# Double-buffering the one-hot edge matrices across counting windows, with the raw-weight ring as the second buffer

A Trainium2 kernel in raw Bass, reviewed for correctness before it was run.

## The reference

~~~python
import numpy as np
import jax
import jax.numpy as jnp
def _softmax(x, axis=-1):
    return jax.nn.softmax(x, axis=axis)
def _gelu(x):
    return jax.nn.gelu(x, approximate=True)
def _silu(x):
    return jax.nn.silu(x)
def _sigmoid(x):
    return jax.nn.sigmoid(x)
def _layernorm(x, axis=-1, eps=1e-05):
    m = jnp.mean(x, axis=axis, keepdims=True)
    v = jnp.var(x, axis=axis, keepdims=True)
    return (x - m) / jnp.sqrt(v + eps)
def _scatter_add(tgt, idx, src, axis=0):
    return tgt.at[idx].add(src)
def _segment_sum(src, seg, n):
    return jax.ops.segment_sum(src, seg, n)
kernel_name = 'mk_gnn_resnorm_d2_gnn_r16_efde8f'
def setup_inputs(seed: int=0):
    np.random.seed(seed)
    _w = jnp.asarray
    def _rec_inputs():
        import jax
        import jax.numpy as jnp
        _gk = jax.random.key(seed)
        x = -6.415e-05 + 1 * jax.random.normal(jax.random.fold_in(_gk, 1), (625, 1024), jnp.float32)
        src = jax.random.randint(jax.random.fold_in(_gk, 2), (20000,), 0, 625, jnp.int32)
        dst = jax.random.randint(jax.random.fold_in(_gk, 3), (20000,), 0, 625, jnp.int32)
        _o = jnp.argsort(dst, stable=True)
        src = src[_o]
        dst = dst[_o]
        edge_type_8 = jax.random.randint(jax.random.fold_in(_gk, 13), (20000,), 0, 8, jnp.int32)
        return (x, src, dst, edge_type_8)
    x, src, dst, edge_type_8 = _rec_inputs()
    def _L0_gnn_setup():
        import jax, jax.numpy as jnp
        import numpy as np
        NEG_SLOPE = 0.1
        EPS = 1e-05
        key = jax.random.key(seed)
        k1, k2, k3, k4, k5 = jax.random.split(key, 5)
        N, E, DIN, DOUT = (625, 10000, 1024, 1024)
        x = jax.random.normal(k1, (N, DIN), dtype=jnp.float32)
        W = jax.random.normal(k2, (DIN, DOUT), dtype=jnp.float32) * 0.02
        a = jax.random.normal(k3, (1, 2 * DOUT), dtype=jnp.float32) * 0.02
        src = jax.random.randint(k4, (E,), 0, N, dtype=jnp.int64)
        dst = jax.random.randint(k5, (E,), 0, N, dtype=jnp.int64)
        return {'x': x, 'W': W, 'a': a, 'src': src, 'dst': dst}
    _L0_gnn_all = _L0_gnn_setup()
    _L0_gnn_in = {k: v for k, v in _L0_gnn_all.items() if k in ('W', 'a')}
    del _L0_gnn_all
    def _L1_gnn_setup():
        import jax, jax.numpy as jnp
        import numpy as np
        N, D, R, E = (625, 1024, 8, 5000)
        def _rgcn(x, edge_index, edge_type, weight, root, bias):
            src, dst = (edge_index[0], edge_index[1])
            msgs = x[src]
            out = x @ root + bias
            n = x.shape[0]
            for r in range(weight.shape[0]):
                mask = (edge_type == r).astype(x.dtype)
                sums = jax.ops.segment_sum(msgs * mask[:, None], dst, num_segments=n)
                cnt = jax.ops.segment_sum(mask, dst, num_segments=n)
                mean = sums / jnp.maximum(cnt, 1.0)[:, None]
                out = out + mean @ weight[r]
            return out
        key = jax.random.key(seed)
        ks = jax.random.split(key, 8)
        s = 1.0 / np.sqrt(D)
        x = jax.random.normal(ks[0], (N, D), dtype=jnp.float32)
        edge_index = jax.random.randint(ks[1], (2, E), 0, N, dtype=jnp.int64)
        edge_type = jax.random.randint(ks[2], (E,), 0, R, dtype=jnp.int64)
        weight = jax.random.normal(ks[3], (R, D, D), dtype=jnp.float32) * s
        root = jax.random.normal(ks[4], (D, D), dtype=jnp.float32) * s
        bias = jnp.zeros((D,), dtype=jnp.float32)
        w_gate = jax.random.normal(ks[5], (2 * D, D), dtype=jnp.float32) * (1.0 / np.sqrt(2 * D))
        b_gate = jnp.zeros((D,), dtype=jnp.float32)
        return {'x': x, 'edge_index': edge_index, 'edge_type': edge_type, 'weight': weight, 'root': root, 'bias': bias, 'w_gate': w_gate, 'b_gate': b_gate}
    _L1_gnn_all = _L1_gnn_setup()
    _L1_gnn_in = {k: v for k, v in _L1_gnn_all.items() if k in ('weight', 'root', 'bias', 'w_gate', 'b_gate')}
    del _L1_gnn_all
    return {'x': x, 'src': src, 'dst': dst, 'edge_type_8': edge_type_8, 'L0_gnn_W': _L0_gnn_in['W'], 'L0_gnn_a': _L0_gnn_in['a'], 'L1_gnn_weight': _L1_gnn_in['weight'], 'L1_gnn_root': _L1_gnn_in['root'], 'L1_gnn_bias': _L1_gnn_in['bias'], 'L1_gnn_w_gate': _L1_gnn_in['w_gate'], 'L1_gnn_b_gate': _L1_gnn_in['b_gate']}
def reference(x, src, dst, edge_type_8, L0_gnn_W, L0_gnn_a, L1_gnn_weight, L1_gnn_root, L1_gnn_bias, L1_gnn_w_gate, L1_gnn_b_gate):
    import jax
    import jax.numpy as jnp
    def _L0_gnn_ref(x, W, a, src, dst):
        import jax, jax.numpy as jnp
        import numpy as np
        NEG_SLOPE = 0.1
        EPS = 1e-05
        N = x.shape[0]
        d = W.shape[1]
        h = x @ W
        a_l, a_r = (a[0, :d], a[0, d:])
        al = h @ a_l
        ar = h @ a_r
        e = jnp.exp(-jax.nn.leaky_relu(al[src] + ar[dst], negative_slope=NEG_SLOPE))
        rowsum = jax.ops.segment_sum(e, src, num_segments=N)
        h_prime = jax.ops.segment_sum(e[:, None] * h[dst], src, num_segments=N)
        h_prime = h_prime / (rowsum[:, None] + EPS)
        return jax.nn.elu(h_prime)
    def _L1_gnn_ref(x, edge_index, edge_type, weight, root, bias, w_gate, b_gate):
        import jax, jax.numpy as jnp
        import numpy as np
        N, D, R, E = (625, 1024, 8, 5000)
        def _rgcn(x, edge_index, edge_type, weight, root, bias):
            src, dst = (edge_index[0], edge_index[1])
            msgs = x[src]
            out = x @ root + bias
            n = x.shape[0]
            for r in range(weight.shape[0]):
                mask = (edge_type == r).astype(x.dtype)
                sums = jax.ops.segment_sum(msgs * mask[:, None], dst, num_segments=n)
                cnt = jax.ops.segment_sum(mask, dst, num_segments=n)
                mean = sums / jnp.maximum(cnt, 1.0)[:, None]
                out = out + mean @ weight[r]
            return out
        u = _rgcn(x, edge_index, edge_type, weight, root, bias)
        z = jnp.concatenate([u, x], axis=1) @ w_gate + b_gate
        h = jnp.tanh(u) * z + x * (1.0 - z)
        return h
    edge_index = jnp.stack([src, dst])
    x = _layernorm(x + _L0_gnn_ref(x, L0_gnn_W, L0_gnn_a, src, dst), axis=-1)
    x = _layernorm(x + _L1_gnn_ref(x, edge_index, edge_type_8, L1_gnn_weight, L1_gnn_root, L1_gnn_bias, L1_gnn_w_gate, L1_gnn_b_gate), axis=-1)
    return x
_drawn_inputs = setup_inputs
def setup_inputs(seed=0):
    import zlib
    import numpy as np
    out = dict(_drawn_inputs(seed))
    spreads = {'L1_gnn_bias': (0.0, 0.1), 'L1_gnn_b_gate': (0.0, 0.1)}
    factors = {}
    for name, (base, spread) in spreads.items():
        noise = np.random.default_rng([zlib.crc32(name.encode()), seed]).standard_normal(out[name].shape)
        drawn = base * np.exp(spread * noise) if base else spread * noise
        out[name] = jnp.asarray(drawn.astype(out[name].dtype))
    for name, factor in factors.items():
        out[name] = (out[name] * factor).astype(out[name].dtype)
    return out
~~~

## The kernel before

This version passed the check below.

Parts that the change does not touch are left out, as marked.

~~~python
import concourse.bass as bass
from concourse import mybir
from contextlib import ExitStack
def gat_rgcn_kernel(nc, dst_cols, src_cols, type_cols, dst_units, xT, x, weights, a, bias, b_gate, counts_dram, out):
    f32 = mybir.dt.float32
    f32r = mybir.dt.float32r
    bf16 = mybir.dt.bfloat16
    f16 = mybir.dt.float16
    i32 = mybir.dt.int32
    i16 = mybir.dt.int16
    ALU = mybir.AluOpType
    ACT = mybir.ActivationFunctionType
    X = mybir.AxisListType.X
    ds = bass.ds
    N, D = x.shape
    P = 128
    KT = D // P
    NT = -(-N // P)
    NP = NT * P
    H2 = D // 2
    R = counts_dram.shape[0]
    EPS = 1e-5
    SLOPE = 0.1
    FLT_MAX = 3.4028234e38
    TILES = dst_cols.shape[1]
    BODY = 5
    ALL_TILES = -(-TILES // BODY) * BODY
    STARTS = ALL_TILES - BODY + 1
    LOOP_END = STARTS * (ALL_TILES // BODY)
    SUB = 2
    UNITS = dst_units.shape[0]
    WIN = P // R
    WINDOWS = NP // WIN
    PER = P // WIN
    CODES = NT * R
    SPLIT = NP // 2
    NE = N + N % 2
    NCOL = [(0, 320), (320, NE - 320)]
    PART_S = (NT + 1) // 2
    RING = 4
    RING_A = 3
    STEPS = R + 1
    ITEMS = 1 + 2 * KT
    GB = 3
    SUMS = 2 * KT
    def rows(t):
        return P if t < NT - 1 else N - P * (NT - 1)
    C_dram = nc.dram_tensor("C_dram", (R, NT, P, NP), f32, kind="Internal").ap()
    edges_dram = nc.dram_tensor("edges_dram", (2, NP), f32, kind="Internal").ap()
    ctx = ExitStack()
    with ctx:
        def sem(name):
            return ctx.enter_context(nc.semaphore(name))
        def sb(name, shape, dt, where=ctx):
            return where.enter_context(nc.sbuf_tensor(name, shape, dt))
        M_hi = [sb("M_hi0", [P, KT, NP], f32r)]
        M_lo = [sb("M_lo0", [P, KT, NP], f32r)]
        w_raw = [sb(f"w_raw{b}", [P, H2], f32) for b in range(RING)]
        w_hi = [sb(f"w_hi{b}", [P, H2], f32r) for b in range(RING)]
        w_lo = [sb(f"w_lo{b}", [P, H2], f32r) for b in range(RING)]
        ident_r = sb("ident", [P, P], f32r)
        ones_r = sb("ones_r", [P, P], f32r)
        pick_r = sb("pick_r", [P, 3], f32r)
        eps_col = sb("eps_col", [P, 1], f32)
        alr = sb("alr", [P, 2 * NT], f32)
        rowsum = sb("rowsum", [P, NT], f32)
        mv = sb("mv", [P, NT, 2], f32)
        scale = [sb(f"scale{b}", [P, NT], f32) for b in range(2)]
        rstd = sb("rstd", [P, NT], f32)
        stats = sb("stats", [P, NT, 2, 6], f32)
# ... lines 71 to 80 left out
        spare_col = dots[:, 6:8]
        key = sb("key", [P, ALL_TILES], f32)
        table = sb("table", [P, NP], f16)
        ident = ident_r[:, :].bitcast(f32)
        ones = ones_r[:, :].bitcast(f32)
        pick = pick_r[:, :].bitcast(f32)
        with ExitStack() as first:
            xT_raw = sb("xT_raw", [P, KT, N], f32, first)
            iota_i = sb("iota_i", [P, NP], i32, first)
            h_raw = sb("h_raw", [P, NT, H2], f32, first)
        M1 = sb("M1", [P, 2, KT, NP], f32r)
        M_lo.append(M1[:, 0, :, :])
        M_hi.append(M1[:, 1, :, :])
# ... lines 94 to 96 left out
        with ExitStack() as early:
# ... lines 98 to 102 left out
            with ExitStack() as setup:
# ... lines 104 to 110 left out
                win_edge = sb("win_edge", [P, 2], f32, setup)
                lohi = sb("lohi", [WINDOWS, 8], f32, setup)
                units_i = sb("units_i", [UNITS, SUB * P], i32, setup)
                unit_mm = sb("unit_mm", [UNITS, 2, SUB], f32, setup)
                unit_diag = sb("unit_diag", [UNITS, 2, SUB, UNITS], f32, setup)
                iota_up = sb("iota_up", [P, SUB, UNITS], f32, setup)
                iota_down = sb("iota_down", [P, SUB, UNITS], f32, setup)
                iota_body = sb("iota_body", [P, ALL_TILES // BODY], f32, setup)
                reach = sb("reach", [WINDOWS, 2, SUB * UNITS], f32, setup)
            att16 = sb("att16", [P, RING_A, NP], i16, early)
            hot = sb("hot", [P, BODY * NP], bf16, early)
            all_r = sb("all_r", [P, PART_S * P], f32r, early)
            with ExitStack() as dotting:
                a_bc = sb("a_bc", [P, 2 * D], f32, dotting)
            al_bc = sb("al_bc", [P, NP], f32, early)
            tmp = [sb(f"tmp{b}", [P, NP], f32, early) for b in range(2)]
            diag = tmp[0]
        with ExitStack() as late:
            with ExitStack() as agg:
                C_hi = sb("C_hi", [P, NT, NP], f32r, agg)
                col_sum = sb("col_sum", [P, NP], f32, agg)
                col_parts = sb("col_parts", [P, 2, NP], f32r, agg)
                x1_lo = sb("x1_lo", [P, NT, D], f32r, agg)
            with ExitStack() as elu:
                gt = [sb(f"gt{b}", [P, D], f32, elu) for b in range(2)]
                et = [sb(f"et{b}", [P, D], f32, elu) for b in range(2)]
            xf = sb("xf", [P, NT, D], f32, late)
            last_raw = [sb(f"last_raw{k}", [P, H2], f32, late) for k in range(KT)]
            space2 = sb("space2", [P, NT * D - KT * H2], f32, late)
            u = sb("u", [P, NT, D], f32, late)
            z = sb("z", [P, NT, D], f32, late)
            x1_hi = sb("x1_hi", [P, NT, D], f32r, late)
        edge_rows = table[0:2, :].bitcast(f32)
        g_parts = [m[:, :, :].rearrange("p a b -> p (a b)") for m in (M_hi[0], M_lo[0])]
        def last_w(low, k):
            return g_parts[low][:, k * H2:(k + 1) * H2]
        ps = ctx.enter_context(nc.psum_tensor("ps", [P, 8 * H2], f32))
        def bank(b, p=P, c0=0, c=H2):
            return ps[0:p, b * H2 + c0:b * H2 + c0 + c]
        def pair(b, p=P):
            return ps[0:p, 2 * b * H2:2 * (b + 1) * H2]
        def xw_bank(t):
            return t if t < NT - 1 else 7
        SUM_BANK = 7
        SUM_COLS = [(0, PART_S * P), (PART_S * P, NP)]
        sum_rows = al_bc[0:2, 0:PART_S * P]
        def turn_bank(j, part):
            return 6 if (j, part) == (NT - 1, 1) else 4
        def turn_blocks(part):
            return (0, PART_S) if part == 0 else (PART_S, NT)
        def hp_pair(t):
            return (0, 1, 2, 3, 2)[t]
        def x1T_pair(t):
            return (1, 0, 1, 3, 2)[t]
        ones_set = sem("ones_set")
        eps_set = sem("eps_set")
# ... lines 167 to 173 left out
        w_hi_done = sem("w_hi_done")
        w_lo_done = sem("w_lo_done")
        w_used = sem("w_used")
        pool_consts = sem("pool_consts")
        dve_step = sem("dve_step")
        consts_done = sem("consts_done")
        units_diag_done = sem("units_diag_done")
        units_bcast = sem("units_bcast")
        lohi_done = sem("lohi_done")
        lohi_turned = sem("lohi_turned")
        row_done = sem("row_done")
        oh_done = sem("oh_done")
        built = [sem(f"built{s}") for s in range(BODY)]
        counted = [sem(f"counted{s}") for s in range(BODY)]
        window_counted = sem("window_counted")
        window_copied = sem("window_copied")
        summed = sem("summed")
        summed_read = sem("summed_read")
        turned = sem("turned")
        turned_read = sem("turned_read")
        flushed = [sem(f"flushed{j}") for j in range(NT)]
        xT_hi_done = sem("xT_hi_done")
        xT_lo_done = sem("xT_lo_done")
        u_ready = sem("u_ready")
        u_drained = sem("u_drained")
        h_hi_done = sem("h_hi_done")
# ... lines 200 to 250 left out
        SEG_Z = 2
        SEG_U = 4
        SEG_G = SEG_U + 2 * STEPS
        def chunk_rows(n, k):
            block = n // 2 if n < SEG_Z else STEPS + 2 if n < SEG_U else n // 2 - 1
            return block * D + k * P, (n % 2) * H2
        def used_before(n):
            return n * (KT - 1)
        def filled(n):
            return n * NT + NT
        def last_bank(t):
            return 5 + t if t < GB else t - GB
        Q = H2 // 2
        AHEAD = 5
        SPREAD = 8
        DOTS_AHEAD = 7
        WARM = 8
        TILEWISE = [(k, t) for t in range(NT) for k in range(AHEAD, KT)]
        def items(w):
            return TILEWISE[len(TILEWISE) * w // SPREAD:len(TILEWISE) * (w + 1) // SPREAD] if w < SPREAD else []
        def tile_w(t):
            return [w for w in range(SPREAD) if (KT - 1, t) in items(w)][0]
        DRAINS = [(t, piece) for t in range(NT) for piece in range(3)]
        DRAIN_FROM = tile_w(0) + 1
        def drains(w):
            n = 2 * (w - DRAIN_FROM) - 1
            return DRAINS[max(n, 0):max(n + 2, 0)]
        AL_W = DRAIN_FROM + len(DRAINS) // 2 + 1
        Z_W = AL_W + 1
        E_W, MULT_W = [], []
        for j in range(NT):
            E_W.append(max(AL_W + 2 + 2 * j, MULT_W[j - 2] + 2 if j >= 2 else 0))
            MULT_W.append(max(E_W[j] + 4, PER * j + 14))
        def hp_w(j):
            return MULT_W[j] + 3 if j < NT - 2 else WINDOWS
        TWINS = AL_W + 2
        def window_bank(w):
            return 2 if w >= TWINS and (WINDOWS - w) % 2 == 0 else 5
        def last_in_pair(w):
            return max([v for v in range(w) if window_bank(v) == window_bank(w)], default=-1)
        PE_ENGINE, DVE_ENGINE = mybir.EngineType.PE, mybir.EngineType.DVE
        def window_range(engine, w):
            why = "a start and a count of passes over the edge list, worked out above"
            return nc.values_load(lohi_row[0:1, w:w + 1], engines=(engine,), min_val=0, max_val=LOOP_END - 1,
                                  skip_runtime_bounds_check_because=why)
        block = ctx.enter_context(nc.Block())
        @block.sync
        def _(sp):
            def load_chunk(n, k, at=None, first=False):
                if not first:
                    sp.wait_ge(w_lo_done, 8 * n + k - RING + 1)
                r0, c0 = at or chunk_rows(n, k)
                sp.dma_start(w_raw[k % RING][:, :], weights[ds(r0, P), c0:c0 + H2]).then_inc(raw_here[k % RING], 16)
            def load_ahead(n, last=False):
                for k in range(KT):
                    if k < KT - RING:
                        load_chunk(n, k + RING)
                    elif not last:
                        load_chunk(n + 1, k + RING - KT)
            def flush(j):
                sp.wait_ge(window_copied, PER * (j + 1) + 1)
                for m in range(NT):
                    sp.dma_start(C_dram[:, m, :, j * P:(j + 1) * P].rearrange("r p n -> p r n"),
                                 Cst[j % 2][:, m, :, :].bitcast(f32)).then_inc(flushed[j], 16)
            def load_counts(i):
                sp.dma_start(C_hi[:, :, :].bitcast(f32), C_dram[ds(i, 1), :, :, :].rearrange("o m p n -> p (o m) n"))\
                  .then_inc(c_here, 16)
            for k in range(KT):
                load_chunk(0, k, first=k < RING)
                sp.dma_start(xT_raw[:, k, :], xT[k * P:(k + 1) * P, :]).then_inc(xT_here[k], 16)
                if k == RING - 1:
                    sp.dma_start(units_i[:, :], dst_units).then_inc(edges_here, 16)
                    sp.dma_start(ints[:, 0, :], dst_cols).then_inc(edges_here, 16)
                    sp.dma_start(ints[:, 1, :], src_cols).then_inc(edges_here, 16)
                    sp.dma_start(ints[:, 2, :], type_cols).then_inc(edges_here, 16)
            sp.dma_start(a_bc[:, :], a[0, :].partition_broadcast(P)).then_inc(a_here, 16)
            for k in range(RING):
                load_chunk(1, k)
            load_ahead(1)
            for j in range(NT - 1):
                flush(j)
            for j in range(NT - 1):
                sp.wait_ge(flushed[j], 16 * NT)
            sp.wait_ge(turned, 2 * (NT - 1))
            for t in range(NT):
                even = P if t < NT - 1 else rows(t) // 16 * 16
                sp.dma_start(u[0:even, t, :], x[t * P:t * P + even, :]).then_inc(x_here[t], 16)
                if even < rows(t):
                    sp.dma_start(u[even:rows(t), t, :], x[t * P + even:N, :]).then_inc(x_here[t], 16)
            flush(NT - 1)
            for k in range(RING):
                load_chunk(SEG_Z, k + RING)
            sp.wait_ge(y_sq_done, NT)
            sp.wait_ge(flushed[NT - 1], 16 * NT)
            load_counts(0)
            sp.wait_ge(turned, 2 * NT)
            for t in range(NT):
                sp.dma_start(z[:, t, :], b_gate.partition_broadcast(P)).then_inc(z_here, 16)
            for k in range(RING):
                load_chunk(SEG_Z + 1, k)
            for k in range(RING):
                load_chunk(SEG_Z + 1, k + RING)
            sp.wait_ge(x1T_ready, NT)
            sp.wait_ge(x1_lo_done, NT)
            for t in range(NT):
                sp.dma_start(u[:, t, :], bias.partition_broadcast(P)).then_inc(u_here, 16)
            for k in range(RING):
                load_chunk(SEG_Z + 2, k)
            def step_loads(i, odd, last):
                for h in range(2):
                    n = 2 * i + SEG_U + h
                    for k in range(KT - RING):
                        load_chunk(n, k + RING, at=((i + 1) * D + (k + RING) * P, h * H2))
                    if h == 1:
                        sp.wait_ge(edges_read, i + 1)
                        sp.dma_start(edges_dram[1 - odd, :].rearrange("(b n) -> b n", b=2), edge_rows).then_inc(edges_stored, 16)
                    for k in range(RING):
                        load_chunk(n + 1, k, at=((i + 1 + h) * D + k * P, (1 - h) * H2))
                sp.wait_ge(edges_stored, 16 * i + 16)
                sp.wait_ge(u_drained, 2 * NT * i + NT * (SEG_U + 1))
                sp.dma_start(scale[1 - odd][:, :], edges_dram[1 - odd, :].rearrange("(t p) -> p t", p=P),
                             allow_slow_non_contiguous=True).then_inc(edges_back, 16)
                if not last:
                    sp.wait_ge(g_ready, ITEMS * (i + 1))
# ... lines 375 to 383 left out
            for k in range(KT):
                r0, c0 = chunk_rows(SEG_G + 1, k)
                sp.dma_start(last_raw[k][:, :], weights[ds(r0, P), c0:c0 + H2]).then_inc(last_here[k], 16)
                if k % 2 == 1:
                    load_chunk(SEG_G, RING + k // 2)
# ... lines 389 to 399 left out
        def _(pool):
            pool.iota(iota_i[:, :], pattern=[[1, CODES], [P // 2, WIN]], base=0, channel_multiplier=0).then_inc(pool_consts, 1)
            pool.iota(part_col[:, :], pattern=[[0, 1]], base=0, channel_multiplier=1,
                      allow_small_or_imprecise_dtypes=True).then_inc(pool_consts, 1)
            pool.iota(iota_s[:, :], pattern=[[1, P]], base=0, channel_multiplier=0,
                      allow_small_or_imprecise_dtypes=True).then_inc(pool_consts, 1)
            pool.iota(iota_up[:, :, :], pattern=[[1, SUB], [SUB, UNITS]], base=1, channel_multiplier=0,
                      allow_small_or_imprecise_dtypes=True).then_inc(pool_consts, 1)
            pool.iota(iota_down[:, :, :], pattern=[[-1, SUB], [-SUB, UNITS]], base=1000, channel_multiplier=0,
                      allow_small_or_imprecise_dtypes=True).then_inc(pool_consts, 1)
            pool.iota(iota_body[:, :], pattern=[[BODY, ALL_TILES // BODY]], base=0, channel_multiplier=0,
                      allow_small_or_imprecise_dtypes=True).then_inc(pool_consts, 1)
            def split_chunk(n, k):
                pool.wait_ge(w_hi_done, 8 * n + k + 1)
# ... lines 414 to 419 left out
            def split_ahead(n, last=False):
                for k in range(KT):
                    if k < KT - RING:
                        split_chunk(n, k + RING)
                    elif not last:
                        split_chunk(n + 1, k + RING - KT)
            pool.wait_ge(window_counted, WINDOWS)
            for k in range(RING):
                split_chunk(SEG_Z, k)
# ... lines 429 to 469 left out
        def _(act):
            act.sem_inc(window_copied, 1)
            def split_chunk(n, k, first=False):
                act.wait_ge(raw_here[k % RING], 32 * n + 16 * (k // RING) + 16)
                if not first:
# ... lines 475 to 477 left out
                    else:
                        act.wait_ge(w_used, used_before(m) + j + 1)
                nc.scalar.copy(w_hi[k % RING][:, :], w_raw[k % RING][:, :]).then_inc(w_hi_done, 1)
            def split_ahead(n, last=False):
                for k in range(KT):
# ... lines 483 to 503 left out
            def copy_window(w):
                j, v = divmod(w, PER)
                act.wait_ge(window_counted, w + 1)
                if v == 0 and j >= 2:
                    act.wait_ge(flushed[j - 2], 16 * NT)
                    act.wait_ge(turned, 2 * (j - 1))
                nc.scalar.copy(Cst[j % 2][:, :, :, v * WIN:(v + 1) * WIN].rearrange("p m r d -> p (m r) d")
                               .rearrange("p (b q) d -> p b q d", b=2),
                               ps[:, window_bank(w) * H2:(window_bank(w) + 2) * H2]
                               .rearrange("p (b n) -> p b n", b=2)[:, :, 0:SPLIT]
                               .rearrange("p b (q d) -> p b q d", d=WIN)).then_inc(window_copied, 1)
            def copy_summed(j, part):
                m0, m1 = turn_blocks(part)
# ... lines 517 to 527 left out
                if j >= 2:
                    act.wait_ge(attT_lo_done, j - 1)
                nc.scalar.activation(tmp[j % 2][:, :], al_bc[:, :], ACT.Identity, bias=alr[:, NT + j:NT + j + 1])\
                  .then_inc(sum_done, 1)
            def exp_e(j):
                act.wait_ge(leaky_done, j + 1)
                nc.scalar.activation(tmp[j % 2][:, :], tmp[j % 2][:, :], ACT.Exp, scale=-1.0).then_inc(exp_done, 1)
            def att_high(j):
                act.wait_ge(att_done, j + 1)
                nc.scalar.copy(M_hi[0][:, j, :], tmp[j % 2][:, :]).then_inc(attT_hi_done, 1)
            for w in range(WINDOWS):
                copy_window(w)
                if Z_W <= w < Z_W + RING:
                    split_chunk(SEG_Z, w - Z_W)
                for j in range(NT - 1):
                    for part in range(2):
                        if w == PER * (j + 1) + 2 * part:
                            copy_summed(j, part)
                        if w == PER * (j + 1) + 2 * part + 1:
                            copy_turned(j, part)
                for t in range(NT):
                    if w == tile_w(t):
                        copy_h(1, t)
                if w == AL_W + 2:
                    act.wait_ge(al_ready, 1)
                    nc.scalar.copy(al_bc[:, :].rearrange("p (b n) -> p b n", b=2),
                                   pair(0).rearrange("p (b n) -> p b n", b=2)[:, :, 0:SPLIT]).then_inc(al_copied, 1)
                for j in range(NT):
                    if w == E_W[j]:
                        add_ar(j)
                for j in range(NT):
                    if w == E_W[j] + 2:
                        exp_e(j)
                for j in range(NT - 1):
                    if w == MULT_W[j]:
                        att_high(j)
            for part in range(2):
                copy_summed(NT - 1, part)
            for part in range(2):
                copy_turned(NT - 1, part)
            att_high(NT - 1)
            def exp_relu(t):
                act.wait_ge(hp_ready, t + 1)
                if t == 0:
                    act.wait_ge(rowsum_done, 1)
                if t >= 2:
                    act.wait_ge(y_done, t - 1)
                    act.wait_ge(y_sq_done, t - 1)
                s = rowsum[0:rows(t), t:t + 1]
                nc.scalar.activation(et[t % 2][0:rows(t), :], pair(hp_pair(t), rows(t)), ACT.Exp, scale=s).then_inc(elu_exp, 1)
                nc.scalar.activation(gt[t % 2][0:rows(t), :], pair(hp_pair(t), rows(t)), ACT.Relu, scale=s).then_inc(hp_read, 1)
            def square(t):
                r = slice(0, rows(t))
                act.wait_ge(y_done, t + 1)
# ... lines 582 to 623 left out
            def sums_high(i, odd, half):
                for e in range(half * SUMS // 2, (half + 1) * SUMS // 2):
                    c0, cn = NCOL[e % 2]
                    act.wait_ge(g_ready, ITEMS * i + e + 2)
                    nc.scalar.copy(M_hi[1 - odd][:, e // 2, c0:c0 + cn], bank(5 + (e + 1) % GB, c=cn)).then_inc(sum_hi_done, 1)
            def step_work(i, odd):
                for half in range(2):
# ... lines 631 to 690 left out
        def _(dve):
# ... lines 692 to 720 left out
            def one_hots(c):
                t0, t1 = ALL_TILES * c // KT, ALL_TILES * (c + 1) // KT
                n = t1 - t0
                v.tensor_tensor(oh_s[:, t0 * P:t1 * P].rearrange("p (t a b) -> p t a b", a=P // 2, b=2),
                                iota_s[:, :].rearrange("p (a b) -> p a b", b=2).unsqueeze(1).broadcast_to([P, n, P // 2, 2]),
                                src_h[:, t0:t1, :].unsqueeze(2).broadcast_to([P, n, P // 2, 2]), ALU.is_equal).then_inc(oh_done, 1)
            def lows(k):
                dve.wait_ge(xT_hi_done, k + 1)
# ... lines 729 to 781 left out
            dve.wait_ge(lohi_turned, 1)
            v.tensor_copy(lohi_row[:, :], ps[0:1, 6 * H2:6 * H2 + WINDOWS]).then_inc(row_done, 1)
            dve.wait_ge(row_done, 1)
            def low_h(t):
# ... lines 786 to 812 left out
                v.scalar_tensor_tensor(tmp[j % 2][:, :], tmp[j % 2][:, :], SLOPE, tmp[j % 2][:, :], ALU.mult, ALU.max)\
                 .then_inc(leaky_done, 1)
            def att_mult(j):
                dve.wait_ge(exp_done, j + 1)
                dve.wait_ge(turned_read, 2 * j + 2)
                v.scalar_tensor_tensor(tmp[j % 2][:, :], tmp[j % 2][:, :], FLT_MAX, att16[:, j % RING_A, :], ALU.min, ALU.mult)\
                 .then_inc(att_done, 1)
            def att_low(j):
                dve.wait_ge(attT_hi_done, j + 1)
                v.tensor_tensor(M_lo[0][:, j, :], tmp[j % 2][:, :], M_hi[0][:, j, :].bitcast(f32), ALU.subtract)\
                 .then_inc(attT_lo_done, 1)
            dve.wait_ge(oh_done, KT)
            turn = dve.alloc_register("dve_turn")
            dve.reg_mov(turn, 1)
            tile_at = dve.alloc_register("dve_tile_at")
            def hots(w):
                n = dve.snap(turn, min_val=1, max_val=WINDOWS * ALL_TILES)
                tile = dve.snap(tile_at, min_val=0, max_val=ALL_TILES - BODY)
                for s in range(BODY):
                    dve.wait_ge(counted[s], n)
                    v.tensor_scalar(hot[:, s * NP:(s + 1) * NP], table[:, :], float(WIN * w),
                                    key[:, ds(tile + s, 1)], ALU.add, ALU.is_equal).then_inc(built[s], 1)
                dve.reg_add(turn, turn, 1)
                dve.reg_add(tile_at, tile_at, BODY)
            for w in range(WINDOWS):
                first_pass = window_range(DVE_ENGINE, w)
                dve.reg_mod(tile_at, first_pass, STARTS)
                with dve.Fori(first_pass, LOOP_END, STARTS + BODY):
                    hots(w)
                if w == 0:
                    split_low(1, AHEAD)
                    for t in range(NT):
                        low_h(t)
                    split_low(1, AHEAD + 1)
# ... lines 847 to 855 left out
                for t, piece in drains(w):
                    drain_h(t, piece)
                if w == AL_W:
                    dve.wait_ge(dot_done, 4 * NT)
                    step(v.tensor_tensor(alr[:, :], dots[:, 0:2 * NT], dots[:, 2 * NT:4 * NT], ALU.add))
# ... lines 861 to 929 left out
            for half in range(2):
                for t in range(NT):
                    r, c = slice(0, rows(t)), slice(half * H2, (half + 1) * H2)
                    dve.wait_ge(u_ready, NT * (SEG_Z + half) + t + 1)
                    v.tensor_tensor(z[r, t, c], bank(t, rows(t)), z[r, t, c], ALU.add).then_inc(u_drained, 1)
            dve.wait_ge(u_here, 16 * NT)
# ... lines 936 to 952 left out
            def edge_counts(i):
                dve.wait_ge(g_ready, ITEMS * i + 1)
                v.tensor_scalar(edge_rows, bank(5, 2, c=SPLIT), 1.0, None, ALU.max).then_inc(g_drained, 1)
                dve.wait_ge(g_drained, ITEMS * (i + 1) + 1)
                dve.sem_inc(edges_read, 1)
            def sum_low(i, odd, e):
                c0, cn = NCOL[e % 2]
                dve.wait_ge(sum_hi_done, SUMS * i + e + 1)
                v.tensor_tensor(M_lo[1 - odd][:, e // 2, c0:c0 + cn], bank(5 + (e + 1) % GB, c=cn),
                                M_hi[1 - odd][:, e // 2, c0:c0 + cn].bitcast(f32), ALU.subtract).then_inc(g_drained, 1)
            def step_work(i, odd):
                for half in range(2):
# ... lines 965 to 1025 left out
            for q in range(2):
                gate_quarter(q, NT - 1, q * Q)
            dve.sem_inc(u_drained, 1)
            for t in range(NT - 1):
                r = slice(0, rows(t))
# ... lines 1031 to 1043 left out
            normalized(NT - 2, h_neg_mean[:, NT - 2:NT - 1], ALU.add)
            gate_quarter(3, last_bank(NT - 1) + 1, 0)
            v.bn_aggr(mv[r, NT - 1, :], quarters[r, :, :]).then_inc(var_done, 1)
            dve.wait_ge(std2_done, NT)
            step(v.reciprocal(rstd[r, NT - 1:NT], rstd[r, NT - 1:NT]))
            for half in range(2):
                c = slice(half * H2, (half + 1) * H2)
                v.tensor_scalar(u[r, NT - 1, c], u[r, NT - 1, c], mv[r, NT - 1, 0:1], rstd[r, NT - 1:NT], ALU.subtract, ALU.mult)\
                 .then_inc(y2_done, 1)
        @block.tensor
        def _(pe):
            mm = nc.tensor.matmul
            for s in range(BODY):
                pe.sem_inc(counted[s], 1)
            def product_item(k, t, lhs_hi, lhs_lo, opens, closes_, to=None):
                c = slice(t * P, t * P + rows(t))
                o = bank(t if to is None else to, rows(t))
                mm(o, lhs_hi[:, k, c], w_hi[k % RING][:, :], start=opens, stop=False)
                mm(o, lhs_lo[:, k, c], w_hi[k % RING][:, :], start=False, stop=False)
                last = mm(o, lhs_hi[:, k, c], w_lo[k % RING][:, :], start=False, stop=closes_)
                if closes_:
                    last.then_inc(u_ready, 1)
                elif t == NT - 1:
                    last.then_inc(w_used, 1)
            def xw_item(half, k, t):
                if t == 0:
# ... lines 1070 to 1110 left out
            mm(ps[0:1, 6 * H2:6 * H2 + WINDOWS], lohi[:, 7:8], ident[0:WINDOWS, 0:WINDOWS],
               start=True, stop=True).then_inc(lohi_turned, 1)
            chunk_items(7)
            for k in range(AHEAD):
                for t in range(NT):
                    xw_item(1, k, t)
            def sum_counts(j, part):
                m0, m1 = turn_blocks(part)
                pe.wait_ge(window_copied, PER * (j + 1) + 1)
                if turn_bank(j, part) == 4:
                    pe.wait_ge(turned_read, 2 * j + part)
# ... lines 1122 to 1125 left out
            def turn_sums(j, part):
                m0, m1 = turn_blocks(part)
                pe.wait_ge(summed_read, 2 * j + part + 1)
                for m in range(m1 - m0):
                    last = mm(bank(turn_bank(j, part), c0=m * P, c=P), all_r[:, m * P:(m + 1) * P], ident_r[:, :], start=True, stop=True)
                last.then_inc(turned, 1)
            def att_h(t, d, half):
# ... lines 1133 to 1135 left out
                mm(o, M_lo[0][k, d, c], h_parts[k, 2 * half, d, :], start=False, stop=False)
                return mm(o, M_hi[0][k, d, c], h_parts[k, 2 * half + 1, d, :], start=False, stop=d == NT - 1)
            def row_sums(d):
                k = slice(0, rows(d))
                for m, att in enumerate((M_hi[0], M_lo[0])):
                    for b, (c0, c1) in enumerate(SUM_COLS):
                        last = mm(bank(SUM_BANK, 2, c=c1 - c0), pick_r[k, 1 - b:3 - b], att[k, d, c0:c1],
                                  start=d == 0 and m == 0 and b == 0, stop=d == NT - 1, skip_group_check=True)
                if d == NT - 1:
                    last.then_inc(sum_rows_ready, 1)
            def turn_row_sums():
                pe.wait_ge(sum_rows_read, 1)
                for t in range(NT):
                    b = 0 if t < PART_S else 1
                    c0 = t * P - SUM_COLS[b][0]
                    last = mm(bank(SUM_BANK, c0=t, c=1), sum_rows[:, c0:c0 + P], ident[0:2, b:b + 1], start=True, stop=True)
                last.then_inc(sums_ready, 1)
            pe.wait_ge(row_done, 1)
            pe.wait_ge(oh_done, KT)
            turn = pe.alloc_register("pe_turn")
            pe.reg_mov(turn, 1)
            edge_at = pe.alloc_register("pe_edge_at")
            def counts(w):
                n = pe.snap(turn, min_val=1, max_val=WINDOWS * ALL_TILES)
                edge = pe.snap(edge_at, min_val=0, max_val=(ALL_TILES - BODY) * P)
                for s in range(BODY):
                    pe.wait_ge(built[s], n)
                    for c in range(2):
                        last = mm(bank(window_bank(w) + c, c=SPLIT), oh_s[:, ds(edge + s * P, P)],
                                  hot[:, s * NP + c * SPLIT:s * NP + (c + 1) * SPLIT],
                                  start=False, stop=False, skip_group_check=True)
                    last.then_inc(counted[s], 1)
                pe.reg_add(turn, turn, 1)
                pe.reg_add(edge_at, edge_at, BODY * P)
            for w in range(WINDOWS):
                first_pass = window_range(PE_ENGINE, w)
                pe.reg_mod(edge_at, first_pass, STARTS)
                pe.reg_mul(edge_at, edge_at, P)
                pe.wait_ge(window_copied, last_in_pair(w) + 2)
                if w == TWINS + (WINDOWS - TWINS) % 2:
                    pe.wait_ge(u_drained, 2 * NT + 4)
                for c in range(2):
                    mm(bank(window_bank(w) + c, c=2), zeros[:, :], zeros[:, 0:2], start=True, stop=False, skip_group_check=True)
                with pe.Fori(first_pass, LOOP_END, STARTS + BODY):
                    counts(w)
                mm(bank(window_bank(w) + 1, c=2), zeros[:, :], zeros[:, 0:2], start=False, stop=True, skip_group_check=True)\
                    .then_inc(window_counted, 1)
                for k, t in items(w):
                    xw_item(1, k, t)
                for j in range(NT - 1):
                    for part in range(2):
                        if w == PER * (j + 1) + 2 * part:
                            sum_counts(j, part)
                        if w == PER * (j + 1) + 2 * part + 1:
                            turn_sums(j, part)
                if w == AL_W + 1:
                    pe.wait_ge(diag_done, 1)
                    pe.wait_ge(u_drained, 3 * NT)
                    for c in range(2):
                        last = mm(bank(c, c=SPLIT), ones, diag[:, c * SPLIT:(c + 1) * SPLIT], start=True, stop=True)
                    last.then_inc(al_ready, 1)
                for j in range(NT - 1):
# ... lines 1198 to 1210 left out
            E = NT - 1
            pe.wait_ge(window_copied, WINDOWS)
            for half in range(2):
                att_h(1, 0, half)
# ... lines 1215 to 1231 left out
            for t in range(NT):
# ... lines 1233 to 1247 left out
                if t == 3:
                    pe.wait_ge(hp_read, 2)
                    turn_x1(0)
                    turn_x1(1)
            def product(n, lhs_hi, lhs_lo, before, open_=True, close=True, sums_before=None):
                for k in range(KT):
                    pe.wait_ge(w_lo_done, 8 * n + k + 1)
# ... lines 1255 to 1260 left out
            def z_items(k, tiles):
                pe.wait_ge(w_lo_done, 8 * SEG_Z + k + 1)
                for t in tiles:
                    product_item(k, t, M_hi[0], M_lo[0], k == 0, k == KT - 1)
            pe.wait_ge(u_drained, NT * (SEG_Z + 1))
            pe.wait_ge(x1T_lo_done, 2)
            for k in range(RING):
# ... lines 1268 to 1358 left out
def kernel(**inputs):
# ... lines 1360 to 1389 left out
    args = [nc.dram_tensor(name, v.shape, mybir.dt.from_np(v.dtype), kind="ExternalInput").ap() for name, v in arrays.items()]
    counts = nc.dram_tensor("counts_dram", (relations, -(-n // 128), 128, 128 * -(-n // 128)), mybir.dt.int16, kind="Internal").ap()
    out = nc.dram_tensor("out", (n, d), mybir.dt.float32, kind="ExternalOutput").ap()
# ... lines 1393 to 1395 left out
~~~

## The change

In the edge-counting phase, VectorE builds five one-hot blocks per pass and TensorE multiplies them into PSUM. With one buffer, VectorE cannot begin a new window until TensorE has read the old blocks. The change gives odd windows a second buffer, which is the raw-weight ring seen as bf16, so it costs no SBUF. Each parity gets its own `built`/`counted` semaphores and turn registers. The first gate-weight chunks, which used to enter that ring during the windows, are loaded and split after the last window.

~~~diff
--- before.py
+++ after.py
@@ -54,9 +54,10 @@
         def sb(name, shape, dt, where=ctx):
             return where.enter_context(nc.sbuf_tensor(name, shape, dt))
         M_hi = [sb("M_hi0", [P, KT, NP], f32r)]
         M_lo = [sb("M_lo0", [P, KT, NP], f32r)]
-        w_raw = [sb(f"w_raw{b}", [P, H2], f32) for b in range(RING)]
+        w_ring = sb("w_raw", [P, RING, H2], f32)
+        w_raw = [w_ring[:, b, :] for b in range(RING)]
         w_hi = [sb(f"w_hi{b}", [P, H2], f32r) for b in range(RING)]
         w_lo = [sb(f"w_lo{b}", [P, H2], f32r) for b in range(RING)]
         ident_r = sb("ident", [P, P], f32r)
         ones_r = sb("ones_r", [P, P], f32r)
@@ -139,8 +140,11 @@
             space2 = sb("space2", [P, NT * D - KT * H2], f32, late)
             u = sb("u", [P, NT, D], f32, late)
             z = sb("z", [P, NT, D], f32, late)
             x1_hi = sb("x1_hi", [P, NT, D], f32r, late)
+        hots_in = [hot[:, :], w_ring[:, :, :].rearrange("p b n -> p (b n)").bitcast(bf16)[:, 0:BODY * NP]]
+        def one_hot(w, s, c0=0, c=NP):
+            return hots_in[w % 2][:, s * NP + c0:s * NP + c0 + c]
         edge_rows = table[0:2, :].bitcast(f32)
         g_parts = [m[:, :, :].rearrange("p a b -> p (a b)") for m in (M_hi[0], M_lo[0])]
         def last_w(low, k):
             return g_parts[low][:, k * H2:(k + 1) * H2]
@@ -182,10 +186,10 @@
         lohi_done = sem("lohi_done")
         lohi_turned = sem("lohi_turned")
         row_done = sem("row_done")
         oh_done = sem("oh_done")
-        built = [sem(f"built{s}") for s in range(BODY)]
-        counted = [sem(f"counted{s}") for s in range(BODY)]
+        built = [[sem(f"built{g}_{s}") for s in range(BODY)] for g in range(2)]
+        counted = [[sem(f"counted{g}_{s}") for s in range(BODY)] for g in range(2)]
         window_counted = sem("window_counted")
         window_copied = sem("window_copied")
         summed = sem("summed")
         summed_read = sem("summed_read")
@@ -275,9 +279,8 @@
         def drains(w):
             n = 2 * (w - DRAIN_FROM) - 1
             return DRAINS[max(n, 0):max(n + 2, 0)]
         AL_W = DRAIN_FROM + len(DRAINS) // 2 + 1
-        Z_W = AL_W + 1
         E_W, MULT_W = [], []
         for j in range(NT):
             E_W.append(max(AL_W + 2 + 2 * j, MULT_W[j - 2] + 2 if j >= 2 else 0))
             MULT_W.append(max(E_W[j] + 4, PER * j + 14))
@@ -325,9 +328,9 @@
                     sp.dma_start(ints[:, 2, :], type_cols).then_inc(edges_here, 16)
             sp.dma_start(a_bc[:, :], a[0, :].partition_broadcast(P)).then_inc(a_here, 16)
             for k in range(RING):
                 load_chunk(1, k)
-            load_ahead(1)
+            load_ahead(1, last=True)
             for j in range(NT - 1):
                 flush(j)
             for j in range(NT - 1):
                 sp.wait_ge(flushed[j], 16 * NT)
@@ -336,8 +339,11 @@
                 even = P if t < NT - 1 else rows(t) // 16 * 16
                 sp.dma_start(u[0:even, t, :], x[t * P:t * P + even, :]).then_inc(x_here[t], 16)
                 if even < rows(t):
                     sp.dma_start(u[even:rows(t), t, :], x[t * P + even:N, :]).then_inc(x_here[t], 16)
+            sp.wait_ge(window_copied, WINDOWS + 1)
+            for k in range(RING):
+                load_chunk(SEG_Z, k)
             flush(NT - 1)
             for k in range(RING):
                 load_chunk(SEG_Z, k + RING)
             sp.wait_ge(y_sq_done, NT)
@@ -536,10 +542,8 @@
                 act.wait_ge(att_done, j + 1)
                 nc.scalar.copy(M_hi[0][:, j, :], tmp[j % 2][:, :]).then_inc(attT_hi_done, 1)
             for w in range(WINDOWS):
                 copy_window(w)
-                if Z_W <= w < Z_W + RING:
-                    split_chunk(SEG_Z, w - Z_W)
                 for j in range(NT - 1):
                     for part in range(2):
                         if w == PER * (j + 1) + 2 * part:
                             copy_summed(j, part)
@@ -565,8 +569,10 @@
                 copy_summed(NT - 1, part)
             for part in range(2):
                 copy_turned(NT - 1, part)
             att_high(NT - 1)
+            for k in range(RING):
+                split_chunk(SEG_Z, k)
             def exp_relu(t):
                 act.wait_ge(hp_ready, t + 1)
                 if t == 0:
                     act.wait_ge(rowsum_done, 1)
@@ -821,18 +827,20 @@
                 dve.wait_ge(attT_hi_done, j + 1)
                 v.tensor_tensor(M_lo[0][:, j, :], tmp[j % 2][:, :], M_hi[0][:, j, :].bitcast(f32), ALU.subtract)\
                  .then_inc(attT_lo_done, 1)
             dve.wait_ge(oh_done, KT)
-            turn = dve.alloc_register("dve_turn")
-            dve.reg_mov(turn, 1)
+            turns = [dve.alloc_register(f"dve_turn{g}") for g in range(2)]
+            for turn in turns:
+                dve.reg_mov(turn, 1)
             tile_at = dve.alloc_register("dve_tile_at")
             def hots(w):
+                turn = turns[w % 2]
                 n = dve.snap(turn, min_val=1, max_val=WINDOWS * ALL_TILES)
                 tile = dve.snap(tile_at, min_val=0, max_val=ALL_TILES - BODY)
                 for s in range(BODY):
-                    dve.wait_ge(counted[s], n)
-                    v.tensor_scalar(hot[:, s * NP:(s + 1) * NP], table[:, :], float(WIN * w),
-                                    key[:, ds(tile + s, 1)], ALU.add, ALU.is_equal).then_inc(built[s], 1)
+                    dve.wait_ge(counted[w % 2][s], n)
+                    v.tensor_scalar(one_hot(w, s), table[:, :], float(WIN * w),
+                                    key[:, ds(tile + s, 1)], ALU.add, ALU.is_equal).then_inc(built[w % 2][s], 1)
                 dve.reg_add(turn, turn, 1)
                 dve.reg_add(tile_at, tile_at, BODY)
             for w in range(WINDOWS):
                 first_pass = window_range(DVE_ENGINE, w)
@@ -1052,10 +1060,11 @@
                  .then_inc(y2_done, 1)
         @block.tensor
         def _(pe):
             mm = nc.tensor.matmul
-            for s in range(BODY):
-                pe.sem_inc(counted[s], 1)
+            for g in range(2):
+                for s in range(BODY):
+                    pe.sem_inc(counted[g][s], 1)
             def product_item(k, t, lhs_hi, lhs_lo, opens, closes_, to=None):
                 c = slice(t * P, t * P + rows(t))
                 o = bank(t if to is None else to, rows(t))
                 mm(o, lhs_hi[:, k, c], w_hi[k % RING][:, :], start=opens, stop=False)
@@ -1151,21 +1160,23 @@
                     last = mm(bank(SUM_BANK, c0=t, c=1), sum_rows[:, c0:c0 + P], ident[0:2, b:b + 1], start=True, stop=True)
                 last.then_inc(sums_ready, 1)
             pe.wait_ge(row_done, 1)
             pe.wait_ge(oh_done, KT)
-            turn = pe.alloc_register("pe_turn")
-            pe.reg_mov(turn, 1)
+            turns = [pe.alloc_register(f"pe_turn{g}") for g in range(2)]
+            for turn in turns:
+                pe.reg_mov(turn, 1)
             edge_at = pe.alloc_register("pe_edge_at")
             def counts(w):
+                turn = turns[w % 2]
                 n = pe.snap(turn, min_val=1, max_val=WINDOWS * ALL_TILES)
                 edge = pe.snap(edge_at, min_val=0, max_val=(ALL_TILES - BODY) * P)
                 for s in range(BODY):
-                    pe.wait_ge(built[s], n)
+                    pe.wait_ge(built[w % 2][s], n)
                     for c in range(2):
                         last = mm(bank(window_bank(w) + c, c=SPLIT), oh_s[:, ds(edge + s * P, P)],
-                                  hot[:, s * NP + c * SPLIT:s * NP + (c + 1) * SPLIT],
+                                  one_hot(w, s, c * SPLIT, SPLIT),
                                   start=False, stop=False, skip_group_check=True)
-                    last.then_inc(counted[s], 1)
+                    last.then_inc(counted[w % 2][s], 1)
                 pe.reg_add(turn, turn, 1)
                 pe.reg_add(edge_at, edge_at, BODY * P)
             for w in range(WINDOWS):
                 first_pass = window_range(PE_ENGINE, w)
~~~

## The check

The check is the build for the chip, then a run in the instruction-level simulator with its race detector on. The run must end, and the outputs must be finite and agree with the reference within bounds. The ways it can end:

A. it passes
B. a data race: two accesses to the same memory (SBUF, PSUM or DRAM) that nothing orders, a PSUM bank conflict among them
C. a semaphore race: a wait that different increments can meet, or an increment or clear that is not ordered with a wait and can change what the wait sees
D. deadlock or hang: instructions wait on each other for ever, whether the build finds the cycle, the simulator stops, or the run times out
E. NaN or inf turns up in an output or on the way
F. wrong values: finite, but they differ from the reference by more than the check allows
G. a read of memory that was never written or still holds another tile's data, or an access out of bounds
H. the build refuses the kernel: no space, an operand or instruction that the hardware rules do not allow, or a check of the builder such as low-precision accumulation
I. the chip stops the program with an error

## The review, before the run

**Shapes and views.** The ring is 4 × 512 fp32, or 8192 bytes per partition, which is 4096 bf16. `BODY * NP` is 5 × 640 = 3200, so the view fits. It covers slots 0–2 and the first 64 fp32 columns of slot 3. `w_raw[b]` is now an access pattern instead of a tensor, and every visible use slices it with `[:, :]`, as `M_lo[1]` already does. Block offsets are 1280·s bytes, so they are aligned. SBUF use is unchanged; ten semaphores and one register per engine are added.

**Handshake.** `counted[g][s]` starts at 1 and both turn registers start at 1. On pass i of a parity, VectorE waits `counted >= i`, meaning pass i−1 has been read. TensorE waits `built >= i`. Window 2's first pass therefore waits for window 0's last pass, whatever the run-time trip counts. Both engines take the trip count from the same `lohi_row` entry and select by `w % 2`, so the counts match.

**Ring before window 1 (least trust).** `counted[1][s] >= 1` holds from the start, so `hots(1)` has no wait of its own protecting the old weights. Protection must come from VectorE's program order.
- Segment 1 chunks 4–7 sit in slots 0–3. Each is loaded, copied by ScalarE to `w_hi`, then read by `split_low`.
- ScalarE's window loop holds no segment 1 split, so those copies precede `copy_window(0)`.
- After window 0, VectorE runs `split_low(1, AHEAD)` and `split_low(1, AHEAD + 1)`, which are chunks 5 and 6. Chunk 7 falls in lines not shown.
- If chunk 7 is also split under `w == 0`, its `w_hi_done` wait of 16 orders the DMA and the ScalarE read before `hots(1)`. VectorE's own read precedes the write in its queue.
- If it were split after `hots(1)`, block 4 (bf16 2560–3199) would overwrite slot 3 from 3072 on, giving a race and a bad low part.
- TensorE needs chunks 6 and 7 together in `items(1)`, which favours a split before window 1.

**Ring after the windows.** `load_ahead(1, last=True)` stops at chunk (1,7). SEG_Z chunks 0–3 now follow `sp.wait_ge(window_copied, WINDOWS + 1)`. That is 41: one initial increment plus 40 windows. It passes only after the last `window_counted`, so every one-hot read and write is over. `load_chunk` also waits `w_lo_done` 13–16, already met.

**Load accounting.** Each slot has 4 loads (64) from segments 0 and 1. The SEG_Z wait is 32·2 + 16 = 80, met by the moved load. Each chunk is loaded once and split once, in the old order. The final `flush` wait is also 41, so putting loads before it blocks nothing.

**Deadlock.** ScalarE's moved splits come after `att_high(NT - 1)` and wait for SyncE's loads. SyncE needs earlier flushes, `turned >= 8` and `window_copied`, all produced earlier. GpSimd already waited `window_counted, WINDOWS` before splitting SEG_Z, so its place is unchanged. In the visible code, TensorE first needs SEG_Z lows in `z_items`, after the attention work. No cycle appears.

**Weaker TensorE-to-VectorE ordering.** VectorE may now lead by a window, so a dependency once implied by `counted` could be lost. The visible VectorE work has explicit waits: `exp_done`, `turned_read`, `attT_hi_done`, `dot_done`. `w_lo` reuse is covered through `w_used` and `w_hi_done`. The reverse chain, VectorE through `built` to TensorE and ScalarE, is unchanged.

**PSUM.** Window banks and `window_copied, last_in_pair(w) + 2` are untouched, and VectorE does not write those banks during the windows.

**Numerics.** The same 0/1 bf16 values enter the same matmuls. The later weight splits are unchanged.

**Initialisation.** Every block is fully written before `built` rises.

The remaining doubt is chunk 7 and hidden dependencies in the omitted lines. What is visible is consistent.

Chances: A 0.66, B 0.18, C 0.02, D 0.03, E 0.01, F 0.05, G 0.01, H 0.03, I 0.01.

Forecast: A

## The result

The version failed with a data race.

~~~text
RaceCondition: Single-core race (core 0)
WRITE(w_raw) without proper synchronization with prior op READ(w_raw) which is DVE instruction #88, but this WRITE is only synchronized with DVE instructions through #86.
Prior Instruction I-2062 : DVE TensorTensor wait:S[w_hi_done]>=16 out=[dt.float32r@w_lo3_set:[[512, 128], [1, 512]]] in=[dt.float32@w_raw_set+1536:[[2048, 128], [1, 512]], dt.float32@w_hi3_set:[[512, 128], [1, 512]]] op=AluOpType.subtract  update:S[w_lo_done]++1
Current Instruction I-2107 : DVE TensorScalarPtr out=[dt.bfloat16@w_raw_set+2560:[[4096, 128], [1, 640]]] in=[dt.float16@table_set:[[640, 128], [1, 640]], 16, dt.float32@key_set:R[DVE_tmp_2112][[160, 128], [1, 1]]] op0=AluOpType.add reverse0=False op1=AluOpType.is_equal reverse1=False apply_transpose=False is_tensor_scalar_addr=False is_scalar_tensor_tensor=False is_tensor_tensor_scan=False negate_second_output=False  update:S[built1_4]++1
~~~

## The repair

A later version passed the same check. Against the failing version:

~~~diff
--- before.py
+++ after.py
@@ -839,18 +839,20 @@
                 for s in range(BODY):
                     dve.wait_ge(counted[w % 2][s], n)
                     v.tensor_scalar(one_hot(w, s), table[:, :], float(WIN * w),
                                     key[:, ds(tile + s, 1)], ALU.add, ALU.is_equal).then_inc(built[w % 2][s], 1)
                 dve.reg_add(turn, turn, 1)
                 dve.reg_add(tile_at, tile_at, BODY)
             for w in range(WINDOWS):
                 first_pass = window_range(DVE_ENGINE, w)
                 dve.reg_mod(tile_at, first_pass, STARTS)
+                if w == 1:
+                    dve.wait_ge(w_lo_done, 2 * KT)
                 with dve.Fori(first_pass, LOOP_END, STARTS + BODY):
                     hots(w)
                 if w == 0:
                     split_low(1, AHEAD)
                     for t in range(NT):
                         low_h(t)
                     split_low(1, AHEAD + 1)
                     dve.wait_ge(a_here, 16)
                     for n in range(DOTS_AHEAD):
~~~

## Why

**The fault.** The second one-hot buffer is a view of the raw-weight ring: `hots_in = [hot[:, :], w_ring[:, :, :].rearrange("p b n -> p (b n)").bitcast(bf16)[:, 0:BODY * NP]]`. The ring gains a second kind of writer, VectorE's one-hot `tensor_scalar`, and no wait orders the reported write after slot 3's last reader.

The prior instruction reads `w_raw` from fp32 element 1536 for 512 elements. That is slot 3, since 3 × 512 = 1536. Its wait, `w_hi_done>=16`, is the value for chunk (1, 7): 8·1 + 7 + 1 = 16. So it is the low-part subtraction of the last segment 1 chunk, and it raises `w_lo_done`.

The current instruction writes 640 bf16 elements from 2560 and raises `built1_4`, so it is block s = 4 of an odd window. In fp32 columns it covers 1280 to 1599, and 1536 to 1599 belong to slot 3. Blocks 0 to 3 end at column 1279, so block 4 is the only one that touches slot 3.

The only wait inside `hots` is `dve.wait_ge(counted[w % 2][s], n)`. For the first odd pass n is 1, and TensorE gives that value at its start with `pe.sem_inc(counted[g][s], 1)`. It therefore says nothing about any VectorE read.

Both instructions run on VectorE, but the detector does not accept queue order as proof that the read has finished. It asks for a wait that follows from the read's completion. By its count the waits so far cover VectorE instructions through #86, and the read is #88.

The ring's earlier writer did have such a wait. In `load_chunk`, `sp.wait_ge(w_lo_done, 8 * n + k - RING + 1)` gives 16 + 3 − 4 + 1 = 16 for the segment `SEG_Z` chunk that next fills slot 3. The new writer entered the ring ahead of that load without the same condition.

**The repair.** Two lines do all of it: `if w == 1:` and `dve.wait_ge(w_lo_done, 2 * KT)`. With `KT` = 8 the wait is for 16, which is one increment for every chunk of segments 0 and 1. The increment of the reported read belongs to the last of those chunks. Once the wait passes, every low-part read of the old ring contents is complete before any block of window 1 is written.

Once is enough. Later odd windows reuse the buffer behind `counted[1][s]`, and the next weight loads wait for `window_copied, WINDOWS + 1`.

This is a cure, not a way of silencing the check, because it adds the missing completion edge. The wait cannot block for ever on the reported increment, since that instruction stands earlier in the same queue. The other lines of the repair's diff are unchanged context.

**Not settled.** The evidence does not show which instruction #86 is or which wait covered it. Nor does it show on which printed or omitted line chunk 7 is split. The window is settled: the report's immediate 16 is `float(WIN * w)` with `WIN` = 16, so w = 1. Window 1 is the first odd window in code order, and the repair at `w == 1` passing agrees with that.

## On a chip

Wrong weights on a chip look unlikely, though nothing shown measures this write-after-read: the skill's "PSUM — Partial Sum Buffer" page calls VectorE's queue strict FIFO, and in the code blocks 0 to 3 stand between the read and block 4. The skill's "VectorE: DVE Perf Modes" page reports real stale data for the neighbouring case, a read after a write with no semaphore, and says that one intervening instruction removed it. Leaving this to queue order therefore rests on timing and not on a stated guarantee.

## The review in hindsight

The review went to the right place. It named the ring before window 1 as least trusted, saw that `counted[1][s] >= 1` holds from the start, and worked out that block 4 reaches slot 3 from bf16 3072.

The wrong step is "VectorE's own read precedes the write in its queue," prepared by "Protection must come from VectorE's program order." It took queue order on one engine as enough and did not ask for a wait. It then looked for danger only in the other order, a split after `hots(1)`. The hidden position of chunk 7 was not the deciding matter: the split came first and the race was still there.

The printed code pointed to the missing edge, though the omitted lines could have held a wait. `load_chunk` guards the same slots with `w_lo_done`, while `hots` has no such wait. VectorE also waits on its own increments elsewhere: `then_inc(row_done, 1)` is followed by `dve.wait_ge(row_done, 1)`, and `edge_counts` raises `g_drained` and then waits for it. The skill's "VectorE: DVE Perf Modes" page also warns that the drain between instructions does not make a same-engine read after a write safe.

Letter B received 0.18; the one race the review spelled out was the other order.

## What to carry to other kernels

When a buffer gets a second use, list the waits that its old writer made before overwriting it, and require each new writer to make the same ones, unless an earlier wait or an explicit drain already covers the same reads, even when it runs on the engine that did the last read. A semaphore that starts with a credit, such as `counted` at 1, says nothing about the old use on the first trip, so the hand-over from the old use needs its own wait or an explicit drain, unless an earlier wait already covers it. Queue order on one engine did not satisfy the race detector here; a wait on the reader's completion count did.
